# A change to a kernel

A Trainium2 kernel in raw Bass. Each change is traced through the code before it is run; then its result is given, and at the end why.

## The inputs

The reference program's inputs, by name, type and shape:

~~~text
L0_attn_x: float32 [1, 2048, 128]
L0_attn_Wq: float32 [128, 1024]
L0_attn_Wk: float32 [128, 1024]
L0_attn_Wv: float32 [128, 1024]
L0_attn_Wo: float32 [1024, 128]
L0_attn_W_feat: float32 [64, 128]
L0_ffn_Wr1: float32 [128, 32]
L0_ffn_br1: float32 [32]
L0_ffn_Wr2: float32 [32, 8]
L0_ffn_br2: float32 [8]
L0_ffn_Ws1: float32 [128, 512]
L0_ffn_bs1: float32 [512]
L0_ffn_Ws2: float32 [512, 128]
L0_ffn_bs2: float32 [128]
L0_ffn_We1: float32 [8, 128, 512]
L0_ffn_be1: float32 [8, 512]
L0_ffn_We2: float32 [8, 512, 128]
L0_ffn_be2: float32 [8, 128]
~~~

## The kernel

This version passes the check below. Parts that the changes do not touch are left out, as marked.

~~~python
from contextlib import ExitStack
import concourse.bass as bass
import concourse.mybir as mybir
F32 = mybir.dt.float32
F32R = mybir.dt.float32r
U32 = mybir.dt.uint32
I32 = mybir.dt.int32
ALU = mybir.AluOpType
ACT = mybir.ActivationFunctionType
AX = mybir.AxisListType
P = 128
HD = 64
NF = 128
HG = 4
NCHUNK = 16
UNIT = 4
TU = UNIT * P
# ... lines 18 to 20 left out
def build(nc, x, Wq, Wk, Wv, Wo, W_feat, Wr1, br1, Wr2, br2, Ws1, bs1, Ws2, bs2, We1, be1, We2, be2, out):
    T, C = x.shape[1], x.shape[2]
    H = Wq.shape[1] // HD
    NG = H // HG
# ... lines 25 to 27 left out
    E, _, I = We1.shape
    IB = I // P
    TOP = 2
    TILES = TOP * NCHUNK + E - 1
    SHIFT = P.bit_length() - 1
    RING = 3
# ... lines 34 to 36 left out
    x_slots = nc.dram_tensor("x_slots", (TILES * P, C), F32, kind="Internal").ap()
    y_slots = nc.dram_tensor("y_slots", (TILES * P, C), F32, kind="Internal").ap()
    with ExitStack() as ctx:
        def sb(name, shape, dt=F32):
            return ctx.enter_context(nc.sbuf_tensor(name, shape, dt))
        def sem(name):
            return ctx.enter_context(nc.semaphore(name))
        x_sb = sb("x_sb", [P, NCHUNK, C])
        xn = sb("xn", [P, NCHUNK, C])
        xT_hi = sb("xT_hi", [P, T], F32R)
        xT_lo = sb("xT_lo", [P, T], F32R)
# ... lines 48 to 52 left out
        minus_mean = sb("minus_mean", [P, NCHUNK])
        w_raw = sb("w_raw", [P, 3, GW])
# ... lines 55 to 64 stand in the diff
        hid = area[:, 0:2 * I * UNIT].rearrange("p (s b t) -> p s b t", s=2, b=IB)
        v1 = sb("v1", [P, 2, UNIT, HG, EV])
        causal = sb("causal", [P, P])
        den = sb("den", [P, HG])
# ... lines 69 to 72 left out
        small = sb("small", [P, used])
        probs = small[:, places["probs"]].rearrange("p (h q) -> p h q", h=HG)
        k_tok = small[:, places["k_tok"]].rearrange("p (h f) -> p h f", h=HG)
        state = small[:, places["state"]].rearrange("p (s h e) -> p s h e", s=2, h=HG)
        y = small[:, places["y"]].rearrange("p (h d) -> p h d", h=HG)
        yT = small[:, places["yT"]].rearrange("p (b t) -> p b t", b=2)
# ... lines 79 to 85 stand in the diff
        br1_c = sb("br1_c", [R, 1])
        wr2 = sb("wr2", [R + 1, E])
        gate = sb("gate", [P, NCHUNK, E])
# ... lines 89 to 92 left out
        top_e = sb("top_e", [P, NCHUNK, 2])
        tp = sb("tp", [P, 2, NCHUNK])
# ... lines 95 to 101 stand in the diff
        upto = sb("upto", [P, NCHUNK, E])
        count_i = sb("count_i", [P, E], I32)
        tiles_of = sb("tiles_of", [P, E])
        tile_end = sb("tile_end", [P, E])
        slot_base = sb("slot_base", [P, E])
        slot_f = sb("slot_f", [P, TOP, NCHUNK])
        slot = sb("slot", [P, TOP, NCHUNK], U32)
        iota_t = sb("iota_t", [P, TILES, E - 1])
        expert_f = sb("expert_f", [P, TILES])
        expert = sb("expert", [P, TILES], I32)
        wtokT = sb("wtokT", [P, P])
        be2_bd = sb("be2_bd", [P, NCHUNK, C])
        bs2_b = sb("bs2_b", [P, C])
# ... lines 115 to 123 stand in the diff
        got = e1_raw[:, :, :].rearrange("p a (b k c) -> p (a b) k c", b=2, k=TOP)
        bank = [ctx.enter_context(nc.psum_tensor(f"bank{i}", [P, 512], F32)) for i in range(8)]
        PROJ, VY, FEAT, SCORE, KTOK, OUT, STATE = bank[0], bank[1], bank[2:4], bank[4], bank[5], bank[6], bank[7]
# ... lines 127 to 133 stand in the diff
        bd_zero = sem("bd_zero")
        half_done = sem("half_done")
        var_done, eps_done, pow_done, rstd_done = sem("var_done"), sem("eps_done"), sem("pow_done"), sem("rstd_done")
        r_split = sem("r_split")
        w_hi_done = [sem("wq_hi_done"), sem("wk_hi_done"), sem("wv_hi_done")]
        w_split = [sem("wq_split"), sem("wk_split"), sem("wv_split")]
        hi_done = sem("hi_done")
        e1_split = sem("e1_split")
        xn_done, xn_half_done = sem("xn_done"), sem("xn_half_done")
        xt_ready, xhi_done, xlo_done = sem("xt_ready"), sem("xhi_done"), sem("xlo_done")
        dve = sem("dve")
# ... lines 145 to 151 stand in the diff
        outp_ready, y_done = sem("outp_ready"), sem("y_done")
        vy_ready, v_done, yt_ready, yt_done = sem("vy_ready"), sem("v_done"), sem("yt_ready"), sem("yt_done")
        den_done, lgs_done = sem("den_done"), sem("lgs_done")
        st_ready, st_done, s_added = sem("st_ready"), sem("st_done"), sem("s_added")
        chosen_done, rank_ready, rank_done, slots_done = sem("chosen_done"), sem("rank_ready"), sem("rank_done"), sem("slots_done")
        experts_done, scattered, zeroed = sem("experts_done"), sem("scattered"), sem("zeroed")
        xg_in = [sem(f"xg_in{i}") for i in range(RING)]
        h_ready, h_done = sem("h_ready"), sem("h_done")
        o_ready, o_done = sem("o_ready"), sem("o_done")
        t_placed, t_ready, t_hi, t_lo = sem("t_placed"), sem("t_ready"), sem("t_hi"), sem("t_lo")
        l1_ready, l1_biased, l1_done = sem("l1_ready"), sem("l1_biased"), sem("l1_done")
        ht_ready, ht_done = sem("ht_ready"), sem("ht_done")
        l2_ready, l2_done = sem("l2_ready"), sem("l2_done")
        stored, gathered, combined = sem("stored"), [sem(f"gathered{i}") for i in range(4)], sem("combined")
        g_done, m_done, res_done = sem("g_done"), sem("m_done"), sem("res_done")
        block = ctx.enter_context(nc.Block())
        FEAT_AHEAD, PROJ_AHEAD = 4, 5
        def group_0(step, after, between):
            for i in range(-PROJ_AHEAD, NCHUNK):
                step(0, i, NCHUNK)
                between(i)
            after(0)
        def other_groups(eng, step, after, between, first_chunk):
            end = NG * NCHUNK
            for i in range(-PROJ_AHEAD, 0):
                step(1, i, end)
            first_chunk()
            with eng.Fori(1, NG - 1) as g:
                for i in range(NCHUNK):
                    step(g, i, end)
                after(g)
            for i in range(NCHUNK):
                step(NG - 1, i, end)
                between(i)
            after(NG - 1)
        def proj_bank(i):
            return SCORE if i < 0 and (i + PROJ_AHEAD) % 2 else PROJ
        def ahead(g, i, by, end):
            return i + by >= 0 and not (isinstance(g, int) and g * NCHUNK + i + by >= end)
# ... lines 191 to 193 left out
        def over_tiles(eng, turn):
# ... lines 195 to 197 left out
            with eng.Fori(0, last // RING) as r:
                for k in range(RING):
                    turn(r * RING + k, k)
            for s in range(last, TILES):
                turn(s, s % RING)
# ... lines 203 to 209 stand in the diff
            for u in range(NU):
                sp.dma_start(x_sb[:, u * UNIT:(u + 1) * UNIT, :], x_d[:, u * UNIT:(u + 1) * UNIT, :]).then_inc(x_in[u], 16)
            for j, (src, arrived) in enumerate(((Wq, w_in[0]), (Wk, w_in[1]), (Wv, w_in[2]))):
                sp.dma_start(w_raw[:, j, :], src[:, 0:GW]).then_inc(arrived, 16)
            sp.wait_ge(bd_zero, 1)
            sp.dma_start(wr1[:, 0:R], Wr1).then_inc(r_in, 16)
# ... lines 216 to 246 stand in the diff
                             x_slots[m * per * P:(m + 1) * per * P, :].rearrange("(n p) c -> p n c", p=P)).then_inc(xg_in[m], 16)
            with sp.Fori(1, NG - 1) as g:
                for j, src in enumerate((Wq, Wk, Wv)):
                    sp.wait_ge(w_split[j], g + 1)
                    sp.dma_start(w_raw[:, j, :], src[:, bass.ds((g + 1) * GW, GW)]).then_inc(w_in[j], 16)
            for u in range(NU):
                sp.wait_ge(res_done, u + 1)
                sp.dma_start(out_d[:, u * UNIT:(u + 1) * UNIT, :], x_sb[:, u * UNIT:(u + 1) * UNIT, :]).then_inc(out_done, 16)
            sp.wait_ge(out_done, 16 * NU)
        @block.gpsimd
        def _(pool):
            nc.gpsimd.memset(ident[:, :], 0.0).then_inc(consts_done, 1)
            pool.wait_ge(consts_done, 1)
# ... lines 260 to 274 left out
            for u in range(NU):
                part = slice(u * UNIT, (u + 1) * UNIT)
                pool.wait_ge(var_done, u + 1)
                nc.gpsimd.tensor_scalar(rstd[:, part], mean_var[:, part, 1], LN_EPS, None, ALU.add).then_inc(eps_done, 1)
                pool.wait_ge(eps_done, u + 1)
                nc.gpsimd.tensor_tensor(rstd[:, part], rstd[:, part], minus_half[:, part], ALU.pow).then_inc(pow_done, 1)
            nc.gpsimd.affine_select(out=before[:, :], in_=before[:, :], compare_op=ALU.is_gt, fill=0.0, base=0,
                                    pattern=[[1, P]], channel_multiplier=-1).then_inc(consts_done, 1)
            splits = [0]
            def split(hi, lo, raw):
                nc.gpsimd.tensor_copy(hi, raw).then_inc(hi_done, 1)
                splits[0] += 1
                pool.wait_ge(hi_done, splits[0])
                return nc.gpsimd.tensor_tensor(lo, raw, hi.bitcast(F32), ALU.subtract)
# ... lines 289 to 317 stand in the diff
                nc.tensor.matmul(dst, l_hi, r_hi, start=start, stop=False)
                nc.tensor.matmul(dst, l_hi, r_lo, start=False, stop=False)
                return nc.tensor.matmul(dst, l_lo, r_hi, start=False, stop=stop)
            pe.wait_ge(consts_done, 2)
# ... lines 322 to 328 left out
            def step(g, i, end):
# ... lines 330 to 332 left out
                if attends:
# ... lines 334 to 339 left out
                    if i < NCHUNK - 1:
                        for h in range(HG):
                            last = nc.tensor.transpose(KTOK[:, h * P:(h + 1) * P],
                                                       phi[:, u, 1, h, c * P:(c + 1) * P], ident[:, :])
                        last.then_inc(ktok_ready, 1)
                def feature(h):
# ... lines 346 to 356 stand in the diff
                    if b == 0 and t0 == 0:
# ... lines 358 to 367 stand in the diff
                def values():
                    j = (i + FEAT_AHEAD) % NCHUNK
                    if j == 0:
                        pe.wait_ge(w_split[2], g + (i + FEAT_AHEAD) // NCHUNK + 1)
                    if i > -FEAT_AHEAD:
                        pe.wait_ge(v_done, n + FEAT_AHEAD)
# ... lines 374 to 376 left out
                if i < 0:
                    if g == 0 and i == -PROJ_AHEAD:
                        pe.wait_ge(xlo_done, 1)
                    if g == 0 and i == -PROJ_AHEAD + 1:
                        pe.wait_ge(xlo_done, NU)
# ... lines 382 to 398 stand in the diff
                        pe.wait_ge(v_done, n + UNIT)
                    for h in range(HG):
# ... lines 401 to 428 left out
            def after(g):
                output(g, NCHUNK - 1, OUT)
            def between(i):
                u = i + PROJ_AHEAD
                if u < NU:
                    if u == 0:
                        pe.wait_ge(r_split, 1)
                    if u == NU - 1:
                        pe.wait_ge(rh_done, 1)
                    pe.wait_ge(xlo_done, u + 1)
                    mm3(router_bank[u][:, :], wr1_hi, wr1_lo, xT_hi[:, u * TU:(u + 1) * TU],
                        xT_lo[:, u * TU:(u + 1) * TU]).then_inc(rh_ready, 1)
                if u == NU:
                    pe.wait_ge(half_done, 1)
                    pe.wait_ge(rh_done, NU)
                    for n in range(NCHUNK):
                        last = nc.tensor.matmul(STATE[:, n * E:(n + 1) * E],
                                                hr[:, n * P:(n + 1) * P], wr2[:, :], start=True, stop=True)
                    last.then_inc(lg_ready, 1)
                    pe.wait_ge(lg_done, 1)
                if i == 9:
                    pe.wait_ge(chosen_done, 1)
                    nc.tensor.matmul(KTOK[:, 0:P], before[:, :], wtmp[:, :, :], start=True, stop=True)
                    nc.tensor.matmul(KTOK[:, P:2 * P], ones[:, :], wtmp[:, :, :], start=True,
                                     stop=True).then_inc(rank_ready, 1)
                    pe.wait_ge(rank_done, 1)
            pe.wait_ge(wo_in, 16)
# ... lines 456 to 466 stand in the diff
                for b in range(IB):
                    if u > 0:
# ... lines 469 to 475 stand in the diff
                    shared_first(u + 1)
                pe.wait_ge(h_done, (u + 1) * IB)
                if u >= 2:
                    pe.wait_ge(o_done, u - 1)
                dst = bank[4 + u % 2]
                nc.tensor.matmul(dst[:, :], wtokT[:, :], be2_bd[:, u * UNIT:(u + 1) * UNIT, :], start=True,
                                 stop=False, skip_group_check=True)
                for c in range(UNIT):
                    for b in range(IB):
                        last = nc.tensor.matmul(dst[:, c * P:(c + 1) * P], hid[:, u % 2, b, c * P:(c + 1) * P],
# ... lines 486 to 491 stand in the diff
                return pe.snap(experts[k], min_val=0, max_val=E - 1)
            def turn(s, k):
# ... lines 494 to 498 left out
                if within(s, X_AHEAD):
# ... lines 500 to 502 left out
                    nc.tensor.transpose(bank[3][:, 0:P], x_ring[:, k, :], ident[:, :]).then_inc(t_ready, 1)
                if within(s, L1_AHEAD):
                    kk = (k + L1_AHEAD) % RING
# ... lines 506 to 513 stand in the diff
                    pe.reg_load(experts[k], expert[0:1, bass.ds(s + X_AHEAD, 1)])
                if within(s, 0):
                    pe.wait_ge(ht_done, s + 1)
# ... lines 517 to 521 left out
            pe.wait_ge(l1_done, TILES)
            other_groups(pe, step, after, nothing, lambda: pe.wait_ge(l2_done, TILES))
        @block.scalar
        def _(act):
# ... lines 526 to 549 left out
            def step(g, i, end):
                n = g * NCHUNK + i
                if i in RESPLIT and not isinstance(g, int):
                    j, slots = RESPLIT[i]
                    act.wait_ge(w_in[j], g * 16 + 32)
                    act.wait_ge(vy_ready if j == 2 else proj_ready, g * NCHUNK + slots)
                    nc.scalar.copy(w_hi[:, j, :], w_raw[:, j, :]).then_inc(w_hi_done[j], 1)
                if 0 <= i < NCHUNK - 1:
                    act.wait_ge(ktok_ready, g * (NCHUNK - 1) + (i + 1))
                    nc.scalar.copy(k_tok[:, :, :], KTOK[:, :]).then_inc(ktok_done, 1)
                def features(h):
                    b, u = i % UNIT, (i + FEAT_AHEAD) // UNIT % 2
                    act.wait_ge(feat_ready, n * 2 + (2 * FEAT_AHEAD + h + 1))
                    nc.scalar.activation(phi[:, u, b // 2, b % 2 * 2 + h, :], FEAT[h][:, :], ACT.Exp).then_inc(phi_done, 1)
                def values():
                    act.wait_ge(vy_ready, n + FEAT_AHEAD + 1)
                    if i >= 0:
                        act.wait_ge(yt_ready, n + 1)
                    if i == -FEAT_AHEAD:
# ... lines 569 to 587 stand in the diff
                if i >= 0:
                    act.wait_ge(yt_ready, n + 1)
                    nc.scalar.copy(yT[:, :, :], VY[:, GW:2 * GW]).then_inc(yt_done, 1)
            def after(g):
                pass
            def between(i):
                u = i + PROJ_AHEAD
                if u < NU:
                    act.wait_ge(rh_ready, u + 1)
                    nc.scalar.activation(hr[0:R, u * TU:(u + 1) * TU], router_bank[u][0:R, :], ACT.Relu,
                                         bias=br1_c[:, :]).then_inc(rh_done, 1)
                if i == 2:
                    act.wait_ge(lgs_done, 1)
                    nc.scalar.activation(gate[:, :, :], gate[:, :, :], ACT.Exp).then_inc(ex_done, 1)
                if i == 5:
                    act.wait_ge(d_done, 1)
                    nc.scalar.activation(row2[:, :], row2[:, :], ACT.Exp, scale=0.5).then_inc(e2x_done, 1)
# ... lines 605 to 619 left out
            def turn(s, k):
# ... lines 621 to 626 left out
                if within(s, L1_AHEAD):
                    kk = (k + L1_AHEAD) % RING
                    act.wait_ge(l1_biased, s + (L1_AHEAD + 1))
                    nc.scalar.activation(h_tile[:, kk, :], h_tile[:, kk, :], ACT.Silu).then_inc(l1_done, 1)
            over_tiles(act, turn)
            def gate_steps(i):
                if i == GATE_STEP:
                    act.wait_ge(combined, NCHUNK)
                    nc.scalar.activation(acc[:, :, :], acc[:, :, :], ACT.Silu).then_inc(g_done, 1)
            other_groups(act, step, after, gate_steps, lambda: None)
        @block.vector
        def _(vec):
            chain = [0]
            def link(ins):
# ... lines 641 to 648 stand in the diff
                for n in range(u * UNIT, (u + 1) * UNIT):
                    last = nc.vector.bn_stats(stats[:, n, :], x_sb[:, n, :])
                link(last)
# ... lines 652 to 654 left out
            def scale(u):
                part = slice(u * UNIT, (u + 1) * UNIT)
                vec.wait_ge(pow_done, u + 1)
                nc.vector.scalar_tensor_tensor(minus_mean[:, part], mean_var[:, part, 0], -1.0, rstd[:, part],
                                               ALU.mult, ALU.mult).then_inc(rstd_done, 1)
# ... lines 660 to 663 left out
            def low_part(u):
                vec.wait_ge(xhi_done, u + 1)
                t = slice(u * TU, (u + 1) * TU)
                nc.vector.tensor_tensor(xT_lo[:, t], bank[u][:, :], xT_hi[:, t].bitcast(F32),
                                        ALU.subtract).then_inc(xlo_done, 1)
# ... lines 669 to 677 left out
            vec.wait_ge(w_hi_done[0], 1)
            nc.vector.tensor_tensor(w_lo[:, 0, :], w_raw[:, 0, :], w_hi[:, 0, :].bitcast(F32),
# ... lines 680 to 685 stand in the diff
                                        ALU.subtract).then_inc(w_split[j], 1)
            def step(g, i, end):
                n = g * NCHUNK + i
                if i in RESPLIT and not isinstance(g, int):
                    j = RESPLIT[i][0]
                    vec.wait_ge(w_hi_done[j], g + 2)
                    nc.vector.tensor_tensor(w_lo[:, j, :], w_raw[:, j, :], w_hi[:, j, :].bitcast(F32),
                                            ALU.subtract).then_inc(w_split[j], 1)
                if i >= 0:
                    vec.wait_ge(score_ready, n + 1)
                    nc.vector.tensor_tensor(probs[:, :, :], SCORE[:, :].rearrange("p (h q) -> p h q", q=P),
# ... lines 697 to 705 stand in the diff
                    nc.vector.tensor_scalar(den[:, :], o[:, :, HD], NF * EPS, None, ALU.add).then_inc(den_done, 1)
                    vec.wait_ge(den_done, n * 2 + 1)
                    nc.vector.reciprocal(den[:, :], den[:, :]).then_inc(den_done, 1)
                    vec.wait_ge(den_done, n * 2 + 2)
                    nc.vector.tensor_tensor(y[:, :, :], o[:, :, 0:HD], den[:, :].unsqueeze(2).to_broadcast([P, HG, HD]),
                                            ALU.mult).then_inc(y_done, 1)
                    vec.wait_ge(st_ready, g * (NCHUNK + 1) + (i + 1))
                    if i > 0:
                        gather(i - 1, STATE)
                    if i < NCHUNK - 1:
                        new, old = state[:, (i + 1) % 2, :, :], state[:, i % 2, :, :]
                        delta = STATE[:, 0:HG * EV].rearrange("p (h e) -> p h e", e=EV)
                        if i == 0:
                            nc.vector.tensor_copy(new, delta).then_inc(st_done, 1)
                        else:
                            vec.wait_ge(st_done, g * (NCHUNK - 1) + i)
                            nc.vector.tensor_tensor(new, delta, old, ALU.add).then_inc(st_done, 1)
            def gather(i, src):
                nc.vector.tensor_tensor(s_sum[:, i, :], src[:, 384:384 + C], s_sum[:, i, :], ALU.add).then_inc(s_added, 1)
            def after(g):
                vec.wait_ge(st_ready, g * (NCHUNK + 1) + (NCHUNK + 1))
                gather(NCHUNK - 1, OUT)
# ... lines 728 to 733 stand in the diff
                if i == 1:
                    vec.wait_ge(lg_done, 1)
                    link(nc.vector.tensor_reduce(row1[:, :], gate[:, :, :], AX.X, ALU.max))
                    nc.vector.tensor_tensor(gate[:, :, :], gate[:, :, :], bc(row1[:, :]), ALU.subtract).then_inc(lgs_done, 1)
                if i == 3:
                    vec.wait_ge(ex_done, 1)
# ... lines 740 to 760 left out
                if i == 9:
# ... lines 762 to 781 left out
                    nc.vector.tensor_copy(slot[:, :, :], slot_f[:, :, :]).then_inc(slots_done, 1)
                if i == 10:
                    link(nc.vector.tensor_tensor(iota_t[:, :, :], iota_t[:, :, :],
                                                 tile_end[:, 0:E - 1].unsqueeze(1).to_broadcast([P, TILES, E - 1]), ALU.is_ge))
                    link(nc.vector.tensor_reduce(expert_f[:, :], iota_t[:, :, :], AX.X, ALU.add))
                    nc.vector.tensor_copy(expert[:, :], expert_f[:, :]).then_inc(experts_done, 1)
                    for k in range(TOP):
# ... lines 789 to 801 stand in the diff
                nc.vector.tensor_tensor(acc[:, u * UNIT:(u + 1) * UNIT, :],
# ... lines 803 to 808 stand in the diff
                if within(s, L1_AHEAD):
                    kk = (k + L1_AHEAD) % RING
                    of = nc.vector.value_load(expert[0:1, bass.ds(s + L1_AHEAD, 1)], min_val=0, max_val=E - 1)
                    vec.wait_ge(l1_ready, s + (L1_AHEAD + 1))
                    nc.vector.tensor_tensor(h_tile[:, kk, :], bank[kk][:, :], e1_b[:, bass.ds(of, 1), :], ALU.add).then_inc(l1_biased, 1)
                if within(s, X_AHEAD):
                    vec.wait_ge(t_hi, s + (X_AHEAD + 1))
                    nc.vector.tensor_tensor(xg_lo[:, k, :], bank[3][:, 0:P], xg_hi[:, k, :].bitcast(F32),
                                            ALU.subtract).then_inc(t_lo, 1)
                if within(s, PLACE_AHEAD):
                    nc.vector.tensor_copy(x_ring[:, (k + PLACE_AHEAD) % RING, :],
                                          x_tiles[:, bass.ds(s + PLACE_AHEAD, 1), :]).then_inc(t_placed, 1)
                if within(s, 0):
                    vec.wait_ge(l2_ready, s + 1)
                    nc.vector.tensor_copy(y_tiles[:, bass.ds(s, 1), :], bank[5 + k][:, 0:C]).then_inc(l2_done, 1)
            over_tiles(vec, turn)
            def finish(u):
                part = slice(u * UNIT, (u + 1) * UNIT)
                nc.vector.tensor_tensor(s_sum[:, part, :], s_sum[:, part, :], acc[:, part, :], ALU.mult).then_inc(m_done, 1)
# ... lines 828 to 844 stand in the diff
NAMES = ['L0_attn_x', 'L0_attn_Wq', 'L0_attn_Wk', 'L0_attn_Wv', 'L0_attn_Wo', 'L0_attn_W_feat',
         'L0_ffn_Wr1', 'L0_ffn_br1', 'L0_ffn_Wr2', 'L0_ffn_br2', 'L0_ffn_Ws1', 'L0_ffn_bs1', 'L0_ffn_Ws2',
# ... lines 847 to 861 left out
~~~

## The check

Each version is built for the chip and then run in the instruction-level simulator with its race detector on. The run must end, and the outputs must be finite and agree with the reference within bounds. A version can fail by a data race, a semaphore race, a deadlock, NaN or inf, wrong values, a read of memory that it has not written, or a refusal by the build. The simulator fills memory that was never written with NaN and refuses most reads of bytes that still belong to an earlier tile. The race detector takes semaphore waits and drains, with what follows from them, as order. Queue order serves between TensorE's matmuls and transposes, except in the row-tile case below; on another engine it does not order a compute instruction's write after an earlier compute instruction's read, whatever the distance. It also counts as data races, when nothing orders them, two engines on one PSUM bank and 32-partition quadrant, reads included; two matmuls from different row tiles of one tiling mode into one bank and quadrant; and two Pool instructions in which different Q7 cores both read or both write the same 16 partitions, the cores being counted from each operand's start partition. A wait on an engine's compute instruction covers its earlier compute instructions. Most reads of SBUF or PSUM bytes last written under another tensor's name are refused, padding included.

## Change 1, to the kernel above

~~~diff
--- before.py
+++ after.py
@@ -55,10 +55,10 @@
         w_hi = sb("w_hi", [P, 3, GW], F32R)
         w_lo = sb("w_lo", [P, 3, GW], F32R)
         wo = sb("wo", [P, H * HD // P, C])
-        wf_q = sb("wf_q", [P, 2, NF])
-        area = sb("area", [P, 5 * HG * TU])
+        wf_hi = sb("wf_hi", [P, 2, NF], F32R)
+        wf_lo = sb("wf_lo", [P, 2, NF], F32R)
+        area = sb("area", [P, max(4 * HG * TU, 2 * TILES * C)])
         phi = area[:, 0:4 * HG * TU].rearrange("p (u a h t) -> p u a h t", u=2, a=2, h=HG)
-        stack = area[:, 4 * HG * TU:].rearrange("p (s h t) -> p s h t", s=2, h=2)
         hr = area[0:R + 1, 2 * HG * TU:2 * HG * TU + T]
         y_tiles = area[:, 0:TILES * C].rearrange("p (n c) -> p n c", c=C)
         x_tiles = area[:, TILES * C:2 * TILES * C].rearrange("p (n c) -> p n c", c=C)
@@ -79,7 +79,8 @@
         h_tile = small[:, 0:RING * I].rearrange("p (s i) -> p s i", s=RING)
         hT_tile = small[:, RING * I:(RING + 1) * I].rearrange("p (b t) -> p b t", b=IB)
         s_sum = sb("s_sum", [P, NCHUNK, C])
-        wr1 = sb("wr1", [P, P])
+        wr1 = small[:, 0:P]
+        wf_raw = small[:, P:P + 2 * NF].rearrange("p (h f) -> p h f", h=2)
         xg_hi = sb("xg_hi", [P, RING, P], F32R)
         xg_lo = sb("xg_lo", [P, RING, P], F32R)
         wr1_hi, wr1_lo = xg_hi[:, 0, :], xg_lo[:, 0, :]
@@ -95,7 +96,7 @@
         iota_e = sb("iota_e", [P, NCHUNK, E])
         wtok = sb("wtok", [P, NCHUNK, E])
         chosen = sb("chosen", [P, TOP, NCHUNK, E])
-        wtmp = sb("wtmp", [P, NCHUNK, E])
+        wtmp = gate
         before = sb("before", [P, P])
         ones = sb("ones", [P, P])
         ranks = sb("ranks", [P, 2, NCHUNK, E])
@@ -115,9 +116,13 @@
         e1_raw = sb("e1_raw", [P, 2, I])
         e1_hi = sb("e1_hi", [P, E + 1, I], F32R)
         e1_lo = sb("e1_lo", [P, E + 1, I], F32R)
+        EARLY = E + 1 - 4 * TU // I
+        stack_hi = e1_hi[:, EARLY:, :].rearrange("p e i -> p (e i)").rearrange("p (s h t) -> p s h t", s=2, h=2)
+        stack_lo = e1_lo[:, EARLY:, :].rearrange("p e i -> p (e i)").rearrange("p (s h t) -> p s h t", s=2, h=2)
         s1_rows = sb("s1_rows", [P, P])
         s1_b = sb("s1_b", [P, IB])
         e1_b = sb("e1_b", [P, E, I])
+        squares = e1_b[:, 0:2, :]
         e2 = sb("e2", [P, E + 1, IB, C])
         acc = xn
         x_ring = e1_raw[:, 0, 0:RING * C].rearrange("p (s c) -> p s c", c=C)
@@ -127,7 +132,7 @@
         x_in = [sem(f"x_in{i}") for i in range(NU)]
         w_in = [sem("wq_in"), sem("wk_in"), sem("wv_in")]
         wo_in, wf_in = sem("wo_in"), sem("wf_in")
-        r_in, b_in, e2_in, bd_in = sem("r_in"), sem("b_in"), sem("e2_in"), sem("bd_in")
+        r_in, b_in, e2_in, bd_in, e1b_in = sem("r_in"), sem("b_in"), sem("e2_in"), sem("bd_in"), sem("e1b_in")
         e1_in = [sem("e1_in0"), sem("e1_in1")]
         out_done = sem("out_done")
         consts_done = sem("consts_done")
@@ -145,7 +150,9 @@
         rh_ready, rh_done, lg_ready = sem("rh_ready"), sem("rh_done"), sem("lg_ready")
         lg_done, ex_done, d_done, e2x_done = sem("lg_done"), sem("ex_done"), sem("d_done"), sem("e2x_done")
         w_done, wt_ready, wt_done = sem("w_done"), sem("wt_ready"), sem("wt_done")
-        proj_ready, q_copied, q_squared = sem("proj_ready"), sem("q_copied"), sem("q_squared")
+        wf_high, wf_split = sem("wf_high"), sem("wf_split")
+        proj_ready = sem("proj_ready")
+        q_high, q_low, squared, sq_high, sq_half_low, sq_low = sem("q_high"), sem("q_low"), sem("squared"), sem("sq_high"), sem("sq_half_low"), sem("sq_low")
         feat_ready, phi_done = sem("feat_ready"), sem("phi_done")
         score_ready, masked = sem("score_ready"), sem("masked")
         ktok_ready, ktok_done = sem("ktok_ready"), sem("ktok_done")
@@ -203,7 +210,8 @@
         def within(s, by):
             return not isinstance(s, int) or 0 <= s + by < TILES
         RESPLIT = {9: (0, 14), 11: (1, 16), 12: (2, 16)}
-        GATE_STEP = 12
+        GATHERS = {i: (i // 3 * 4 + 2, i // 3 * 4 + 3) if i % 3 == 2 else (i // 3 * 4 + i % 3,) for i in range(NCHUNK // 4 * 3)}
+        GATE_STEP = 13
         ZERO_DMAS = -(-TILES // NCHUNK)
         @block.sync
         def _(sp):
@@ -216,31 +224,37 @@
             sp.dma_start(br1_c[:, :], br1.rearrange("(r a) -> r a", a=1)).then_inc(r_in, 16)
             sp.dma_start(wr2[0:R, :], Wr2).then_inc(r_in, 16)
             sp.dma_start(wr2[R:R + 1, :], br2.rearrange("(a e) -> a e", a=1)).then_inc(r_in, 16)
-            sp.dma_start(wf_q[0:HD, 0, :], W_feat).then_inc(wf_in, 16)
-            sp.dma_start(wf_q[HD:P, 1, :], W_feat).then_inc(wf_in, 16)
+            sp.dma_start(wf_raw[0:HD, 0, :], W_feat).then_inc(wf_in, 16)
+            sp.dma_start(wf_raw[HD:P, 1, :], W_feat).then_inc(wf_in, 16)
             sp.dma_start(wo[:, :, :], Wo.rearrange("(b p) c -> p b c", p=P)).then_inc(wo_in, 16)
             for j, src in enumerate((Wq, Wk, Wv)):
                 sp.wait_ge(w_split[j], 1)
                 sp.dma_start(w_raw[:, j, :], src[:, GW:2 * GW]).then_inc(w_in[j], 16)
+            def first_layer(e):
+                if e >= 2:
+                    sp.wait_ge(e1_split, e - 1)
+                sp.dma_start(e1_raw[:, e % 2, :], Ws1 if e == 0 else We1[e - 1]).then_inc(e1_in[e % 2], 16)
+            first_layer(0)
+            first_layer(1)
             sp.wait_ge(bd_zero, 2)
             slots_by_row = x_slots.rearrange("(p n) c -> p n c", p=P)
             for n in range(0, TILES, NCHUNK):
                 w = min(NCHUNK, TILES - n)
                 sp.dma_start(slots_by_row[:, n:n + w, :], be2_bd[:, 0:w, :]).then_inc(zeroed, 16)
-            for e in range(E + 1):
-                if e >= 2:
-                    sp.wait_ge(e1_split, e - 1)
-                sp.dma_start(e1_raw[:, e % 2, :], Ws1 if e == E else We1[e]).then_inc(e1_in[e % 2], 16)
             sp.dma_start(s1_rows[0:IB, :], bs1.rearrange("(b p) -> b p", p=P)).then_inc(b_in, 16)
             sp.dma_start(bs2_b[:, :], bs2.rearrange("(a c) -> a c", a=1).broadcast_to([P, C])).then_inc(b_in, 16)
-            sp.dma_start(e1_b[:, :, :], be1.rearrange("(a e) i -> a e i", a=1).broadcast_to([P, E, I])).then_inc(b_in, 16)
             sp.dma_start(e2[:, 0:E, :, :], We2.rearrange("e (b p) c -> p e b c", p=P)).then_inc(e2_in, 16)
             sp.dma_start(e2[:, E, :, :], Ws2.rearrange("(b p) c -> p b c", p=P)).then_inc(e2_in, 16)
+            for e in range(2, EARLY + 2):
+                first_layer(e)
             sp.wait_ge(zeroed, 16 * ZERO_DMAS)
             for n in range(NCHUNK):
                 sp.dma_start(be2_bd[n * E:(n + 1) * E, n, :], be2).then_inc(bd_in, 16)
+            for e in range(EARLY + 2, E + 1):
+                first_layer(e)
             sp.wait_ge(scattered, 16 * TOP * NCHUNK)
             sp.wait_ge(s_added, NCHUNK)
+            sp.dma_start(e1_b[:, :, :], be1.rearrange("(a e) i -> a e i", a=1).broadcast_to([P, E, I])).then_inc(e1b_in, 16)
             per = TILES // RING
             for m in range(RING):
                 sp.dma_start(x_tiles[:, m * per:(m + 1) * per, :],
@@ -289,29 +303,77 @@
             pool.wait_ge(r_in, 64)
             split(wr1_hi, wr1_lo, wr1[:, :]).then_inc(r_split, 1)
             nc.gpsimd.memset(v1[:, :, :, :, :], 1.0).then_inc(consts_done, 1)
-            nc.gpsimd.memset(s_sum[:, :, :], 0.0).then_inc(consts_done, 1)
-            nc.gpsimd.memset(be2_bd[:, :, :], 0.0).then_inc(bd_zero, 1)
-            for e in range(E + 1):
+            pool.wait_ge(r_split, 1)
+            pool.wait_ge(consts_done, 5)
+            def step(g, i, end):
+                if ahead(g, i, PROJ_AHEAD, end):
+                    s = (i + PROJ_AHEAD) % 2
+                    slot_end = g * NCHUNK + (i + PROJ_AHEAD + 1)
+                    def low(rows, h):
+                        return nc.gpsimd.tensor_tensor(stack_lo[rows, s, h, :], squares[rows, s, :],
+                                                       stack_hi[rows, s, h, :].bitcast(F32), ALU.subtract)
+                    if not isinstance(slot_end, int) or slot_end > 1:
+                        pool.wait_ge(sq_low, slot_end - 1)
+                    pool.wait_ge(sq_high, slot_end)
+                    low(slice(HD, P), 0).then_inc(sq_half_low, 1)
+                    pool.wait_ge(sq_half_low, slot_end)
+                    low(slice(0, HD), 1).then_inc(sq_low, 1)
+            def scatter(k, n):
+                nc.gpsimd.indirect_dma_start(x_slots, bass.IndirectOffsetOnAxis(ap=slot[:, k, n:n + 1], axis=0),
+                                             xn[:, n, :], None).then_inc(scattered, 16)
+            SCATTER_STEP, PER_STEP = 10, 2
+            def first_layer(e):
                 pool.wait_ge(e1_in[e % 2], 16 * (e // 2 + 1))
                 split(e1_hi[:, e, :], e1_lo[:, e, :], e1_raw[:, e % 2, :]).then_inc(e1_split, 1)
-            pool.wait_ge(slots_done, 1)
-            pool.wait_ge(zeroed, 16 * ZERO_DMAS)
-            for n in range(NCHUNK):
-                for k in range(TOP):
-                    nc.gpsimd.indirect_dma_start(x_slots, bass.IndirectOffsetOnAxis(ap=slot[:, k, n:n + 1], axis=0),
-                                                 xn[:, n, :], None).then_inc(scattered, 16)
+            def between(i):
+                if -1 <= i < EARLY + 1:
+                    pool.wait_ge(sq_low, i + PROJ_AHEAD + 1)
+                if i == -1:
+                    nc.gpsimd.memset(s_sum[:, :, :], 0.0).then_inc(consts_done, 1)
+                    pool.wait_ge(consts_done, 6)
+                if i == 0:
+                    nc.gpsimd.memset(be2_bd[:, :, :], 0.0).then_inc(bd_zero, 1)
+                    pool.wait_ge(bd_zero, 2)
+                if 1 <= i < EARLY + 1:
+                    first_layer(i - 1)
+                    pool.wait_ge(e1_split, i)
+                if i >= SCATTER_STEP:
+                    if i == SCATTER_STEP:
+                        pool.wait_ge(slots_done, 1)
+                        pool.wait_ge(zeroed, 16 * ZERO_DMAS)
+                    first = (i - SCATTER_STEP) * PER_STEP
+                    for n in range(first, min(first + PER_STEP, NCHUNK)):
+                        for k in range(TOP):
+                            scatter(k, n)
+                    pool.wait_ge(scattered, 16 * TOP * (first + PER_STEP))
+            def after(g):
+                pass
+            group_0(step, after, between)
+            pool.wait_ge(s_added, NCHUNK)
+            pool.wait_ge(sq_low, NCHUNK)
+            for e in range(EARLY, E + 1):
+                first_layer(e)
+                for n in range((NCHUNK - SCATTER_STEP) * PER_STEP, NCHUNK):
+                    if (n - EARLY) % (E + 1 - EARLY) == e - EARLY:
+                        for k in range(TOP):
+                            scatter(k, n)
             by_tile = y_slots.rearrange("(n p) c -> p n c", p=P)
             with pool.Fori(0, TILES // RING) as r:
                 pool.wait_ge(l2_done, r * RING + RING)
                 at = bass.ds(r * RING, RING)
                 nc.gpsimd.dma_start(by_tile[:, at, :], y_tiles[:, at, :]).then_inc(stored, 16)
-            pool.wait_ge(stored, 16 * (TILES // RING))
-            for n in range(NCHUNK):
-                if n >= 4:
-                    pool.wait_ge(combined, n - 3)
-                for k in range(TOP):
-                    nc.gpsimd.indirect_dma_start(got[:, n % 4, k, :], None, y_slots,
-                                                 bass.IndirectOffsetOnAxis(ap=slot[:, k, n:n + 1], axis=0)).then_inc(gathered[n % 4], 16)
+            def gather_chunks(i):
+                for n in GATHERS.get(i, ()):
+                    if n == 0:
+                        pool.wait_ge(stored, 16 * (TILES // RING))
+                    if n >= 4:
+                        pool.wait_ge(combined, n - 3)
+                    for k in range(TOP):
+                        nc.gpsimd.indirect_dma_start(got[:, n % 4, k, :], None, y_slots,
+                                                     bass.IndirectOffsetOnAxis(ap=slot[:, k, n:n + 1], axis=0)).then_inc(gathered[n % 4], 16)
+                for n in GATHERS.get(i, ()):
+                    pool.wait_ge(gathered[n % 4], 16 * TOP * (n // 4 + 1))
+            other_groups(pool, step, after, gather_chunks, lambda: None)
         @block.tensor
         def _(pe):
             def mm3(dst, l_hi, l_lo, r_hi, r_lo, start=True, stop=True):
@@ -346,11 +408,12 @@
                     j = n + FEAT_AHEAD
                     s = (i + FEAT_AHEAD) % 2
                     if h == 0:
-                        pe.wait_ge(q_squared, j + 1)
+                        pe.wait_ge(q_low, j + 1)
+                        pe.wait_ge(sq_low, j + 1)
                     if not isinstance(j, int) or j > 0:
                         pe.wait_ge(phi_done, j * 2 + (h - 1))
-                    nc.tensor.matmul(FEAT[h][:, :], wf_q[:, h, :], stack[:, s, h, :],
-                                     start=True, stop=True).then_inc(feat_ready, 1)
+                    mm3(FEAT[h][:, :], wf_hi[:, h, :], wf_lo[:, h, :], stack_hi[:, s, h, :],
+                        stack_lo[:, s, h, :]).then_inc(feat_ready, 1)
                 def project():
                     b = (i + PROJ_AHEAD) % UNIT
                     t0 = (i + PROJ_AHEAD) % NCHUNK // UNIT * TU
@@ -358,10 +421,9 @@
                         pe.wait_ge(w_split[0], g + (i + PROJ_AHEAD) // NCHUNK + 1)
                     if b == 2 and t0 == 0:
                         pe.wait_ge(w_split[1], g + (i + PROJ_AHEAD) // NCHUNK + 1)
-                    if i >= 0:
-                        pe.wait_ge(q_copied, n + PROJ_AHEAD)
-                    elif i >= 2 - PROJ_AHEAD:
-                        pe.wait_ge(q_copied, n + PROJ_AHEAD - 1)
+                    if i >= 2 - PROJ_AHEAD:
+                        left = n + (PROJ_AHEAD if i >= 0 else PROJ_AHEAD - 1)
+                        pe.wait_ge(q_low, left)
                     cols = slice(b % 2 * P, b % 2 * P + P)
                     mm3(proj_bank(i)[:, :], w_hi[:, b // 2, cols], w_lo[:, b // 2, cols], xT_hi[:, t0:t0 + TU],
                         xT_lo[:, t0:t0 + TU]).then_inc(proj_ready, 1)
@@ -382,17 +444,17 @@
                     project()
                     if ahead(g, i, FEAT_AHEAD, end):
                         values()
+                elif ahead(g, i, PROJ_AHEAD, end):
+                    project()
                 if ahead(g, i, FEAT_AHEAD, end):
                     if i == -FEAT_AHEAD:
-                        pe.wait_ge(wf_in, 32)
+                        pe.wait_ge(wf_split, 1)
                     feature(0)
                 if attends and i > 0:
                     pe.wait_ge(st_done, g * (NCHUNK - 1) + i)
                     for h in range(HG):
                         nc.tensor.matmul(OUT[:, h * EV:(h + 1) * EV], phi[:, u, 0, h, c * P:(c + 1) * P],
                                          state[:, i % 2, h, :], start=(h == 0), stop=False, skip_group_check=True)
-                if i >= 0 and ahead(g, i, PROJ_AHEAD, end):
-                    project()
                 if attends:
                     pe.wait_ge(masked, n + 1)
                     if c == 0:
@@ -456,11 +518,11 @@
             group_0(step, after, between)
             pe.wait_ge(s_added, NCHUNK)
             pe.wait_ge(w_done, 1)
-            pe.wait_ge(b_in, 48)
+            pe.wait_ge(b_in, 32)
             nc.tensor.transpose(bank[0][:, 0:P], wtok[:, :, :], ident[:, :])
             nc.tensor.transpose(bank[0][:, P:2 * P], s1_rows[:, :], ident[:, :]).then_inc(wt_ready, 1)
             pe.wait_ge(wt_done, 1)
-            pe.wait_ge(e1_split, E + 1)
+            pe.wait_ge(e1_split, 1)
             pe.wait_ge(e2_in, 32)
             pe.wait_ge(bd_in, 16 * NCHUNK)
             def shared_first(u):
@@ -469,7 +531,7 @@
                         pe.wait_ge(h_done, (u - 1) * IB + b + 1)
                     cols = slice(b * P, (b + 1) * P)
                     t = slice(u * TU, (u + 1) * TU)
-                    mm3(bank[b][:, :], e1_hi[:, E, cols], e1_lo[:, E, cols], xT_hi[:, t], xT_lo[:, t]).then_inc(h_ready, 1)
+                    mm3(bank[b][:, :], e1_hi[:, 0, cols], e1_lo[:, 0, cols], xT_hi[:, t], xT_lo[:, t]).then_inc(h_ready, 1)
             shared_first(0)
             for u in range(NU):
                 if u + 1 < NU:
@@ -486,6 +548,7 @@
                                                 e2[:, E, b, :], start=False, stop=(b == IB - 1), skip_group_check=True)
                 last.then_inc(o_ready, 1)
             pe.wait_ge(o_done, NU)
+            pe.wait_ge(e1_split, E + 1)
             pe.wait_ge(experts_done, 1)
             experts = [pe.alloc_register(f"pe_expert{k}") for k in range(RING)]
             def expert_of(k):
@@ -506,8 +569,8 @@
                     if not within(s, X_AHEAD):
                         pe.wait_ge(t_lo, s + (L1_AHEAD + 1))
                     of = expert_of(kk)
-                    mm3(bank[kk][:, :], xg_hi[:, kk, :], xg_lo[:, kk, :], e1_hi[:, bass.ds(of, 1), :],
-                        e1_lo[:, bass.ds(of, 1), :]).then_inc(l1_ready, 1)
+                    mm3(bank[kk][:, :], xg_hi[:, kk, :], xg_lo[:, kk, :], e1_hi[:, 1:, :][:, bass.ds(of, 1), :],
+                        e1_lo[:, 1:, :][:, bass.ds(of, 1), :]).then_inc(l1_ready, 1)
                 if within(s, 0):
                     of = expert_of(k)
                 if within(s, X_AHEAD):
@@ -569,19 +632,20 @@
                         act.wait_ge(consts_done, 5)
                     nc.scalar.copy(v1[:, (i + FEAT_AHEAD) // UNIT % 2, i % UNIT, :, 0:HD],
                                    VY[:, 0:GW].rearrange("p (h d) -> p h d", d=HD)).then_inc(v_done, 1)
-                if i >= 0 and ahead(g, i, FEAT_AHEAD, end):
-                    features(0)
                 if ahead(g, i, PROJ_AHEAD, end):
                     s = (i + PROJ_AHEAD) % 2
-                    act.wait_ge(q_copied, n + PROJ_AHEAD + 1)
-                    nc.scalar.activation(stack[HD:P, s, 0, :], stack[0:HD, s, 0, :], ACT.Square)
-                    nc.scalar.activation(stack[0:HD, s, 1, :], stack[HD:P, s, 1, :], ACT.Square).then_inc(q_squared, 1)
+                    act.wait_ge(proj_ready, n + PROJ_AHEAD + 1)
+                    nc.scalar.activation(squares[HD:P, s, :], proj_bank(i)[0:HD, :], ACT.Square)
+                    nc.scalar.activation(squares[0:HD, s, :], proj_bank(i)[HD:P, :], ACT.Square).then_inc(squared, 1)
+                    act.wait_ge(squared, n + PROJ_AHEAD + 1)
+                    nc.scalar.copy(stack_hi[HD:P, s, 0, :], squares[HD:P, s, :])
+                    nc.scalar.copy(stack_hi[0:HD, s, 1, :], squares[0:HD, s, :]).then_inc(sq_high, 1)
                 if i < 0 and ahead(g, i, FEAT_AHEAD, end):
                     values()
                     if g != 0 and i == -FEAT_AHEAD:
                         act.wait_ge(stored, 16 * (TILES // RING))
+                if ahead(g, i, FEAT_AHEAD, end):
                     features(0)
-                if ahead(g, i, FEAT_AHEAD, end):
                     features(1)
                     if i >= 0:
                         values()
@@ -641,8 +705,8 @@
                 chain[0] += 1
                 ins.then_inc(dve, 1)
                 vec.wait_ge(dve, chain[0])
-            nc.vector.memset(wf_q[HD:P, 0, :], -0.5)
-            nc.vector.memset(wf_q[0:HD, 1, :], -0.5)
+            nc.vector.memset(wf_raw[HD:P, 0, :], -0.5)
+            nc.vector.memset(wf_raw[0:HD, 1, :], -0.5)
             nc.vector.memset(hr[R:R + 1, :], 1.0).then_inc(half_done, 1)
             def moments(u):
                 vec.wait_ge(x_in[u], 16)
@@ -680,6 +744,11 @@
                                     ALU.subtract).then_inc(w_split[0], 1)
             for u in range(1, NU):
                 low_part(u)
+            vec.wait_ge(wf_in, 32)
+            nc.vector.tensor_copy(wf_hi[:, :, :], wf_raw[:, :, :]).then_inc(wf_high, 1)
+            vec.wait_ge(wf_high, 1)
+            nc.vector.tensor_tensor(wf_lo[:, :, :], wf_raw[:, :, :], wf_hi[:, :, :].bitcast(F32),
+                                    ALU.subtract).then_inc(wf_split, 1)
             for j in range(1, 3):
                 vec.wait_ge(w_hi_done[j], 1)
                 nc.vector.tensor_tensor(w_lo[:, j, :], w_raw[:, j, :], w_hi[:, j, :].bitcast(F32),
@@ -697,9 +766,16 @@
                                             causal[:, :].unsqueeze(1).to_broadcast([P, HG, P]), ALU.mult).then_inc(masked, 1)
                 if ahead(g, i, PROJ_AHEAD, end):
                     s = (i + PROJ_AHEAD) % 2
-                    vec.wait_ge(proj_ready, n + PROJ_AHEAD + 1)
-                    nc.vector.tensor_copy(stack[0:HD, s, 0, :], proj_bank(i)[0:HD, :])
-                    nc.vector.tensor_copy(stack[HD:P, s, 1, :], proj_bank(i)[HD:P, :]).then_inc(q_copied, 1)
+                    vec.wait_ge(squared, n + PROJ_AHEAD + 1)
+                    heads = ((slice(0, HD), 0), (slice(HD, P), 1))
+                    for rows, h in heads:
+                        last = nc.vector.tensor_copy(stack_hi[rows, s, h, :], proj_bank(i)[rows, :])
+                    last.then_inc(q_high, 1)
+                    vec.wait_ge(q_high, n + PROJ_AHEAD + 1)
+                    for rows, h in heads:
+                        last = nc.vector.tensor_tensor(stack_lo[rows, s, h, :], proj_bank(i)[rows, :],
+                                                       stack_hi[rows, s, h, :].bitcast(F32), ALU.subtract)
+                    last.then_inc(q_low, 1)
                 if i >= 0:
                     vec.wait_ge(outp_ready, n + 1)
                     o = OUT[:, 0:HG * EV].rearrange("p (h e) -> p h e", e=EV)
@@ -728,6 +804,8 @@
             def bc(a, k=E):
                 return a.unsqueeze(2).to_broadcast([P, NCHUNK, k])
             def between(i):
+                if i == 0:
+                    vec.wait_ge(consts_done, 6)
                 if i == -1:
                     vec.wait_ge(lg_ready, 1)
                     nc.vector.tensor_copy(gate[:, :, :], STATE[:, 0:NCHUNK * E]).then_inc(lg_done, 1)
@@ -789,13 +867,13 @@
                         last = nc.vector.tensor_tensor(chosen[:, k, :, :], chosen[:, k, :, :], bc(tp[:, k, :]), ALU.mult)
                     link(last)
                     nc.vector.tensor_tensor(wtok[:, :, :], chosen[:, 0, :, :], chosen[:, 1, :, :], ALU.add).then_inc(w_done, 1)
-            vec.wait_ge(consts_done, 6)
+            vec.wait_ge(consts_done, 5)
             group_0(step, after, between)
             for j in range(3):
                 vec.wait_ge(w_hi_done[j], 2)
                 nc.vector.tensor_tensor(w_lo[:, j, :], w_raw[:, j, :], w_hi[:, j, :].bitcast(F32),
                                         ALU.subtract).then_inc(w_split[j], 1)
-            vec.wait_ge(b_in, 48)
+            vec.wait_ge(b_in, 32)
             vec.wait_ge(scattered, 16 * TOP * NCHUNK)
             for u in range(NU):
                 vec.wait_ge(o_ready, u + 1)
@@ -803,6 +881,8 @@
                                         bank[4 + u % 2][:, :].rearrange("p (n c) -> p n c", c=C),
                                         bs2_b[:, :].unsqueeze(1).to_broadcast([P, UNIT, C]), ALU.add).then_inc(o_done, 1)
             vec.wait_ge(experts_done, 1)
+            vec.wait_ge(e1b_in, 16)
+            vec.wait_ge(e1_split, E + 1)
             for m in range(RING):
                 vec.wait_ge(xg_in[m], 16)
             def turn(s, k):
@@ -828,17 +908,18 @@
                 vec.wait_ge(m_done, u + 1)
                 nc.vector.tensor_tensor(x_sb[:, part, :], x_sb[:, part, :], s_sum[:, part, :], ALU.add).then_inc(res_done, 1)
             def combine(i):
-                if 1 <= i < 9:
-                    for n in (2 * i - 2, 2 * i - 1):
-                        vec.wait_ge(gathered[n % 4], 16 * TOP * (n // 4 + 1))
-                        link(nc.vector.scalar_tensor_tensor(acc[:, n, :], got[:, n % 4, 0, :], tp[:, 0, n:n + 1],
-                                                            acc[:, n, :], ALU.mult, ALU.add))
-                        nc.vector.scalar_tensor_tensor(acc[:, n, :], got[:, n % 4, 1, :], tp[:, 1, n:n + 1],
-                                                       acc[:, n, :], ALU.mult, ALU.add).then_inc(combined, 1)
-                if i > GATE_STEP:
-                    if i == GATE_STEP + 1:
-                        vec.wait_ge(g_done, 1)
-                    finish(i - GATE_STEP - 1)
+                for n in GATHERS.get(i - 1, ()):
+                    vec.wait_ge(gathered[n % 4], 16 * TOP * (n // 4 + 1))
+                    link(nc.vector.scalar_tensor_tensor(acc[:, n, :], got[:, n % 4, 0, :], tp[:, 0, n:n + 1],
+                                                        acc[:, n, :], ALU.mult, ALU.add))
+                    nc.vector.scalar_tensor_tensor(acc[:, n, :], got[:, n % 4, 1, :], tp[:, 1, n:n + 1],
+                                                   acc[:, n, :], ALU.mult, ALU.add).then_inc(combined, 1)
+                if i == GATE_STEP + 1:
+                    vec.wait_ge(g_done, 1)
+                    finish(0)
+                    finish(1)
+                if i == GATE_STEP + 2:
+                    finish(2)
             other_groups(vec, step, after, combine, lambda: None)
             vec.wait_ge(s_added, NG * NCHUNK)
             finish(NU - 1)
~~~

### Trace

1. The hunks, in order.
- `wf_q` becomes `wf_hi`/`wf_lo`; `area` shrinks; `stack` leaves it.
- `wr1` and `wf_raw` alias `small[:, 0:384]`.
- `wtmp = gate`.
- `stack_hi`/`stack_lo` alias `e1_hi`/`e1_lo[:, EARLY:]`; `squares` aliases `e1_b[:, 0:2]`.
- New semaphores; `GATHERS`; `GATE_STEP = 13`.
- SP: `first_layer` loads spread out, Ws1 at index 0, `e1_b` load late on `e1b_in`.
- Pool: `low` per step; memsets, splits, scatters and gathers interleaved.
- PE: `mm3` features, `project()` earlier, new waits and indices.
- ACT: squares from PSUM, copies to `stack_hi`.
- DVE: `wf` split, hi/lo from `proj_bank`, new waits, `combine` and `finish` regrouped.

2. Sizes. `h_tile` meets a whole bank, so I = 512. `wtok` transposes as 128 columns, so E = 8, TILES = 39 and EARLY = 5. With C = 128, `area` is max(8192, 9984) against 10240 before. Per partition: `wf` +1 KiB, `area` −1 KiB, `wr1` and `wtmp` −0.5 KiB each, so SBUF use falls. Four entries of 512 give 2048 elements, split as s=2, h=2, t=512, which matches TU. `squares[rows, s, :]` is also 512 wide.

3. Does `small` collide with its new tenants? The DVE memsets of `wf_raw` complete under `link(last)` in `moments`, and the DMA halves under `wf_in` 32. Together they fill both halves of both heads. `probs`, `k_tok`, `y` and the rest are written only after PE signals from step 0 on. By then PE has waited on `r_split` 1 (i = −5) and `wf_split` 1 (i = −4), so the readers are finished. The zeroing of `wr1` behind `bd_zero` 1 is left out.

4. First writes of the stack. Let p = n + 5. DVE writes hi and lo for rows 0:64 of h=0 and rows 64:128 of h=1. ACT writes the other two hi quarters and Pool the other two lo quarters. `feature` j waits on `q_low` j+1 and `sq_low` j+1, and `sq_low` follows `sq_high`. All eight quarters exist before the read, under the names `e1_hi` and `e1_lo`.

5. Can slot s be overwritten while still read? At i = −3 (p = 2, slot 0), the last readers were feature j = 0 and Pool's p = 0. ACT waited on `feat_ready` 1 and 2 in step −4, and that feature waited on `sq_low` 1. So ACT's `squares` and `stack_hi` writes are ordered. DVE follows through `squared` p+1 and Pool through `sq_high` p+1. In general ACT's step i−1 waits on both features of j = p−2, for example j = 11 at i = 8.

6. PSUM. ACT reads `proj_bank(i)` after `proj_ready`, and DVE reads it only after `squared`, so no two engines share the bank. In the prologue the banks run PROJ, SCORE, PROJ, SCORE, PROJ. At i = −3 `left` is 1, which frees p = 0. At i = 0 `left` is 5, which frees p = 4. The first score matmul follows feature j = 3, which waited on `q_low` 4 and so frees SCORE (p = 3). The transposes into `bank[0]` after group 0 follow `q_low` 16.

7. Q7 cores. `low(slice(HD, P), 0)` puts core 0 on partitions 64 to 79, where full-width instructions use core 4. The Trainium skill, "GPSIMD Engine Reference", warns that consecutive Pool instructions are no barrier between cores. Its neighbours:
- Before p = 0 stand `r_split` 1 and `consts_done` 5.
- Between trips stands `sq_low` `slot_end - 1`.
- The memsets and splits at i = −1..5 sit between `sq_low` and `consts_done` 6, `bd_zero` 2 or `e1_split` i.
- Scatters and gathers follow `sq_half_low`, and `scattered` or `gathered` waits follow them.
- At p = 16, split e = 8 is covered by PE's `e1_split` 9, then `proj_ready`, then `sq_high` 17.

The last `y_tiles` store is not awaited before p = 16. It shares no bytes with `low`. The Trainium skill, "DMA: Bandwidth & Descriptors", has the SDMA engines move the data while the Q7 cores write descriptors, so no Q7 read of those partitions arises.

8. Handing the aliases back and forth.
- Splits e = 5..8 overwrite the stack after `s_added` 16 and `sq_low` 16. `s_added` follows the last `st_ready`, which is behind all feature matmuls.
- The `e1_b` load waits on `s_added` 16, which follows `sq_low` 16 through PE. DVE waits on `e1b_in` before reading it.
- In group 1, ACT has waited on `l1_biased` 39 before writing `squares`. PE waits on `l1_done` 39 before `proj_ready` 17.
- `x_ring` overwrites `e1_raw` only after the new `e1_split` 9 wait.

9. SP against Pool. Loads e = 0, 1 precede `bd_zero` 2, which Pool gives at i = 0, needing only DMAs already issued. Loads e = 2..6 wait on `e1_split` 1..5, given at i = 1..5. Loads e = 7 and 8 wait on 6 and 7, given by splits 5 and 6 after group 0, whose data is already in. Only one DMA is in flight per `e1_in`. The zero DMAs are issued before `zeroed` is needed at i = 10. No cycle forms.

10. Counts. Scatters at i = 10..15 cover n = 0..11 with waits 64 up to 384, each the full issued total. For the rest, (n−5)%4 sends 13, 14, 15, 12 to e = 5..8, which totals 512. `b_in` now has two DMAs, giving 32. Any ACT wait on it in the left-out lines is not visible. `consts_done` 6 is awaited at `between(0)`, before the first `gather` at i = 1. The expert index `1 + of` matches `We1[e - 1]`, and index 0 holds Ws1.

11. Steady-state progress. PE's step i needs `q_low` and `sq_low` n+5, which come from DVE's and Pool's step i−1. Those need ACT's step i−1, which needs PE's projection of step i−1. Every edge points backwards. RESPLIT at i = 9 waits on 14 projections and at i = 11 on 16, both already issued.

12. Last group. `GATHERS` gives 0:(0), 1:(1), 2:(2,3), 3:(4), up to 11:(14,15). At i = 3, n = 4 needs `combined` 1, from DVE's i = 1. At i = 5, n = 7 needs 4, from DVE's i = 3. `combined` 16 arrives at i = 12, and the gate runs at 13. `finish(0)` and `finish(1)` run at 14 and `finish(2)` at 15. Chunk 11 was added at step 12, and later `den_done` waits cover it. `m_done` still counts 1 to 4 in order.

13. Operands. Pool touches SBUF only, and both of its inputs start on the same partition. Each DVE subtract has one PSUM input and one SBUF input on matching rows. The uses of `gate` and `wtmp` in DVE's routing lines are left out, so that alias cannot be traced.

14. Forecast. No printed line yields a race, a cycle or an unwritten read. The riskiest new access is Pool's `low(slice(HD, P), 0)`, closed by `pool.wait_ge(sq_low, slot_end - 1)` and the waits listed in step 7. The remaining doubt lies in the unseen `wtmp = gate` uses and the unawaited store before p = 16. The version is expected to pass.

Verdict before the run: it passes the check (chance of passing: 66 in 100).

### Result

The version passed the check.

## Why change 1 passed

A near version failed with a data race:

~~~text
RaceCondition: Single-core race (core 0)
WRITE(e1_raw) without proper synchronization with prior op READ(e1_raw) which is Pool instruction #110, but this WRITE is only synchronized with Pool instructions through #109.
Prior Instruction I-413 :  PL TensorTensor wait:S[hi_done]>=10 out=[dt.float32r@e1_lo_set+4096:[[4608, 128], [1, 512]]] in=[dt.float32@e1_raw_set:[[1024, 128], [1, 512]], dt.float32@e1_hi_set+4096:[[4608, 128], [1, 512]]] op=AluOpType.subtract  update:S[e1_split]++1
Current Instruction I-5569 : DVE TensorCopy wait:S[xg_in2]>=16 out=[dt.float32@e1_raw_set:[[1024, 128], [1, 128]]] in=[dt.float32@area_set+4992:[[9984, 128], [1, 128]]]  update:S[t_placed]++1
~~~

From that version to this one:

~~~diff
--- before.py
+++ after.py
@@ -346,4 +346,5 @@
                         for k in range(TOP):
                             scatter(k, n)
+                    pool.wait_ge(scattered, 16 * TOP * (first + PER_STEP))
             def after(g):
                 pass
@@ -371,4 +372,6 @@
                         nc.gpsimd.indirect_dma_start(got[:, n % 4, k, :], None, y_slots,
                                                      bass.IndirectOffsetOnAxis(ap=slot[:, k, n:n + 1], axis=0)).then_inc(gathered[n % 4], 16)
+                for n in GATHERS.get(i, ()):
+                    pool.wait_ge(gathered[n % 4], 16 * TOP * (n // 4 + 1))
             other_groups(pool, step, after, gather_chunks, lambda: None)
         @block.tensor
@@ -880,4 +883,5 @@
             vec.wait_ge(experts_done, 1)
             vec.wait_ge(e1b_in, 16)
+            vec.wait_ge(e1_split, E + 1)
             for m in range(RING):
                 vec.wait_ge(xg_in[m], 16)
~~~

The near version broke at the hand-over of `e1_raw[:, 0]` from weight staging to `x_ring`. The message names the pair.

I-413 is the subtract of split e = 8. `hi_done`>=10 counts `wr1` plus nine first-layer splits (`Ws1` and eight experts), the offset 4096 is 8·512, and it reads slot 0. I-5569 is DVE's first `tensor_copy(x_ring[...], x_tiles[...])`, from `area`+4992 = 39·128.

That copy also stands in the kernel before the change. There PE waited on `e1_split, E + 1` ahead of `shared_first`, and DVE inherited the order through `o_ready`. The change lowers that wait to 1 and moves the full count behind `o_done`, so DVE's first copy no longer inherits it.

DVE's `scattered` 512 does not stand in for it. Chunk 12's scatter is queued after the subtract, but Pool has only waited on `hi_done` 10. That wait covers the hi copy, which `split` issues just before the subtract; the message reports order through #109 and not #110.

The rule comes from the message and the check: a write after another engine's read needs a semaphore path from that read's completion. The Trainium skill, "GPSIMD Engine Reference", states that completion gates semaphore waiters and does not hold back the next Pool instruction.

`vec.wait_ge(e1_split, E + 1)` supplies that path, because split 8's subtract gives increment 9. Neither version was run on a chip.

The trace in hindsight. The forecast was right. Step 8 decided it: "`x_ring` overwrites `e1_raw` only after the new `e1_split` 9 wait", though it missed that PE's moved wait made this line necessary. Step 14 ranked `low` riskiest instead.

Step 7's "`scattered` or `gathered` waits follow them" is false for chunks 12 to 15. Pool's last `scattered` wait is 384, and it is next ordered behind those scatters through `l2_done`.

Step 13's "Each DVE subtract has one PSUM input and one SBUF input" is false for the new `wf_lo` subtract: `wf_raw` and `wf_hi` are both in SBUF, both starting at partition 0. Steps 3, 8 (`st_ready`), 10 (ACT on `b_in`) and 13 rested on left-out lines. Step 2's inferred sizes match the message (4608, 9984). The pass settles the `wtmp = gate` and last-store doubts for the checker only.

To carry over. When a change weakens or moves a wait on one engine, list the later writes on other engines that inherited order through it, aliased buffers first. Of Pool's earlier compute, a wait on a DMA issued from Pool covers only what Pool had waited on or drained before issuing it, not a compute instruction queued just ahead with no wait or drain between.
